# Pacing of the embedding-row gathers on the GpSimd queue

A Trainium2 kernel in raw Bass, reviewed for correctness before it was run.

## The reference

~~~python
import numpy as np
import jax
import jax.numpy as jnp
def _softmax(x, axis=-1):
    return jax.nn.softmax(x, axis=axis)
def _gelu(x):
    return jax.nn.gelu(x, approximate=True)
def _silu(x):
    return jax.nn.silu(x)
def _sigmoid(x):
    return jax.nn.sigmoid(x)
def _layernorm(x, axis=-1, eps=1e-05):
    m = jnp.mean(x, axis=axis, keepdims=True)
    v = jnp.var(x, axis=axis, keepdims=True)
    return (x - m) / jnp.sqrt(v + eps)
def _scatter_add(tgt, idx, src, axis=0):
    return tgt.at[idx].add(src)
def _segment_sum(src, seg, n):
    return jax.ops.segment_sum(src, seg, n)
kernel_name = 'mk_dlrm_tower_d1_rec_r8_b32020'
def setup_inputs(seed: int=0):
    np.random.seed(seed)
    _w = jnp.asarray
    def _rec_inputs():
        import jax
        import jax.numpy as jnp
        _tk = jax.random.key(seed)
        ids = jnp.stack([jax.random.randint(jax.random.fold_in(_tk, 200 + f), (512,), 0, v, jnp.int32) for f, v in enumerate([1000, 125000, 1000, 12500, 12500, 12500, 1000, 12500, 1000, 1250, 125000, 1250, 1250, 1000, 1000, 1250, 1000, 1250, 125000, 1000, 1250, 1000, 12500, 1000, 1000, 1000])], axis=1)
        tbl_0 = 0.05 * jax.random.normal(jax.random.fold_in(_tk, 500 + 0), (1000, 64), jnp.float32)
        tbl_1 = 0.05 * jax.random.normal(jax.random.fold_in(_tk, 500 + 1), (125000, 64), jnp.float32)
        tbl_2 = 0.05 * jax.random.normal(jax.random.fold_in(_tk, 500 + 2), (1000, 64), jnp.float32)
        tbl_3 = 0.05 * jax.random.normal(jax.random.fold_in(_tk, 500 + 3), (12500, 64), jnp.float32)
        tbl_4 = 0.05 * jax.random.normal(jax.random.fold_in(_tk, 500 + 4), (12500, 64), jnp.float32)
        tbl_5 = 0.05 * jax.random.normal(jax.random.fold_in(_tk, 500 + 5), (12500, 64), jnp.float32)
        tbl_6 = 0.05 * jax.random.normal(jax.random.fold_in(_tk, 500 + 6), (1000, 64), jnp.float32)
        tbl_7 = 0.05 * jax.random.normal(jax.random.fold_in(_tk, 500 + 7), (12500, 64), jnp.float32)
        tbl_8 = 0.05 * jax.random.normal(jax.random.fold_in(_tk, 500 + 8), (1000, 64), jnp.float32)
        tbl_9 = 0.05 * jax.random.normal(jax.random.fold_in(_tk, 500 + 9), (1250, 64), jnp.float32)
        tbl_10 = 0.05 * jax.random.normal(jax.random.fold_in(_tk, 500 + 10), (125000, 64), jnp.float32)
        tbl_11 = 0.05 * jax.random.normal(jax.random.fold_in(_tk, 500 + 11), (1250, 64), jnp.float32)
        tbl_12 = 0.05 * jax.random.normal(jax.random.fold_in(_tk, 500 + 12), (1250, 64), jnp.float32)
        tbl_13 = 0.05 * jax.random.normal(jax.random.fold_in(_tk, 500 + 13), (1000, 64), jnp.float32)
        tbl_14 = 0.05 * jax.random.normal(jax.random.fold_in(_tk, 500 + 14), (1000, 64), jnp.float32)
        tbl_15 = 0.05 * jax.random.normal(jax.random.fold_in(_tk, 500 + 15), (1250, 64), jnp.float32)
        tbl_16 = 0.05 * jax.random.normal(jax.random.fold_in(_tk, 500 + 16), (1000, 64), jnp.float32)
        tbl_17 = 0.05 * jax.random.normal(jax.random.fold_in(_tk, 500 + 17), (1250, 64), jnp.float32)
        tbl_18 = 0.05 * jax.random.normal(jax.random.fold_in(_tk, 500 + 18), (125000, 64), jnp.float32)
        tbl_19 = 0.05 * jax.random.normal(jax.random.fold_in(_tk, 500 + 19), (1000, 64), jnp.float32)
        tbl_20 = 0.05 * jax.random.normal(jax.random.fold_in(_tk, 500 + 20), (1250, 64), jnp.float32)
        tbl_21 = 0.05 * jax.random.normal(jax.random.fold_in(_tk, 500 + 21), (1000, 64), jnp.float32)
        tbl_22 = 0.05 * jax.random.normal(jax.random.fold_in(_tk, 500 + 22), (12500, 64), jnp.float32)
        tbl_23 = 0.05 * jax.random.normal(jax.random.fold_in(_tk, 500 + 23), (1000, 64), jnp.float32)
        tbl_24 = 0.05 * jax.random.normal(jax.random.fold_in(_tk, 500 + 24), (1000, 64), jnp.float32)
        tbl_25 = 0.05 * jax.random.normal(jax.random.fold_in(_tk, 500 + 25), (1000, 64), jnp.float32)
        _rk = jax.random.fold_in(_tk, 7)
        r_dense_t = 7.22013e-05 + 1.00017 * jax.random.normal(jax.random.fold_in(_rk, 101), (512, 256), jnp.float32)
        W_top1 = 0.0360844 * jax.random.normal(jax.random.fold_in(_tk, 801), (768, 512), jnp.float32)
        W_top2 = 0.0441942 * jax.random.normal(jax.random.fold_in(_tk, 802), (512, 256), jnp.float32)
        W_top3 = 0.0625 * jax.random.normal(jax.random.fold_in(_tk, 803), (256, 1), jnp.float32)
        b_top1 = jnp.zeros((512,), jnp.float32)
        b_top2 = jnp.zeros((256,), jnp.float32)
        return (r_dense_t, ids, tbl_0, tbl_1, tbl_2, tbl_3, tbl_4, tbl_5, tbl_6, tbl_7, tbl_8, tbl_9, tbl_10, tbl_11, tbl_12, tbl_13, tbl_14, tbl_15, tbl_16, tbl_17, tbl_18, tbl_19, tbl_20, tbl_21, tbl_22, tbl_23, tbl_24, tbl_25, W_top1, b_top1, W_top2, b_top2, W_top3)
    r_dense_t, ids, tbl_0, tbl_1, tbl_2, tbl_3, tbl_4, tbl_5, tbl_6, tbl_7, tbl_8, tbl_9, tbl_10, tbl_11, tbl_12, tbl_13, tbl_14, tbl_15, tbl_16, tbl_17, tbl_18, tbl_19, tbl_20, tbl_21, tbl_22, tbl_23, tbl_24, tbl_25, W_top1, b_top1, W_top2, b_top2, W_top3 = _rec_inputs()
    def _L0_rec_setup():
        import jax, jax.numpy as jnp
        import numpy as np
        EPS = 1e-05
        NI = 33
        TRIL_I, TRIL_J = np.tril_indices(NI, k=-1)
        def layer_norm(x, g, b):
            m = jnp.mean(x, axis=-1, keepdims=True)
            v = jnp.mean(jnp.square(x - m), axis=-1, keepdims=True)
            return (x - m) * jax.lax.rsqrt(v + EPS) * g + b
        key = jax.random.key(seed)
        ks = jax.random.split(key, 8)
        B, D_DENSE, N_SP, D_SP = (4096, 256, 26, 64)
        E, PROJ, MAXD, NFLAT = (128, 32, 512, 528)
        dense_t = jax.random.normal(ks[0], (B, D_DENSE), dtype=jnp.float32)
        sparse_t = jax.random.normal(ks[1], (B, N_SP, D_SP), dtype=jnp.float32)
        Wd = jax.random.normal(ks[2], (E, D_DENSE), dtype=jnp.float32) / np.sqrt(D_DENSE)
        Ws = jax.random.normal(ks[3], (E, D_SP), dtype=jnp.float32) / np.sqrt(D_SP)
        Wsi = jax.random.normal(ks[4], (PROJ, N_SP), dtype=jnp.float32) / np.sqrt(N_SP)
        Wl = jax.random.normal(ks[5], (MAXD, NFLAT), dtype=jnp.float32) / np.sqrt(NFLAT)
        gd = jnp.ones((E,), jnp.float32)
        bd = jnp.zeros((E,), jnp.float32)
        gs = jnp.ones((E,), jnp.float32)
        bs = jnp.zeros((E,), jnp.float32)
        gsi = jnp.ones((PROJ,), jnp.float32)
        bsi = jnp.zeros((PROJ,), jnp.float32)
        gl = jnp.ones((MAXD,), jnp.float32)
        bl = jnp.zeros((MAXD,), jnp.float32)
        return {'dense_t': dense_t, 'sparse_t': sparse_t, 'Wd': Wd, 'gd': gd, 'bd': bd, 'Ws': Ws, 'gs': gs, 'bs': bs, 'Wsi': Wsi, 'gsi': gsi, 'bsi': bsi, 'Wl': Wl, 'gl': gl, 'bl': bl, 'dims_in_use': 384}
    _L0_rec_all = _L0_rec_setup()
    _L0_rec_in = {k: v for k, v in _L0_rec_all.items() if k in ('Wd', 'gd', 'bd', 'Ws', 'gs', 'bs', 'Wsi', 'gsi', 'bsi', 'Wl', 'gl', 'bl')}
    del _L0_rec_all
    return {'r_dense_t': r_dense_t, 'ids': ids, 'tbl_0': tbl_0, 'tbl_1': tbl_1, 'tbl_2': tbl_2, 'tbl_3': tbl_3, 'tbl_4': tbl_4, 'tbl_5': tbl_5, 'tbl_6': tbl_6, 'tbl_7': tbl_7, 'tbl_8': tbl_8, 'tbl_9': tbl_9, 'tbl_10': tbl_10, 'tbl_11': tbl_11, 'tbl_12': tbl_12, 'tbl_13': tbl_13, 'tbl_14': tbl_14, 'tbl_15': tbl_15, 'tbl_16': tbl_16, 'tbl_17': tbl_17, 'tbl_18': tbl_18, 'tbl_19': tbl_19, 'tbl_20': tbl_20, 'tbl_21': tbl_21, 'tbl_22': tbl_22, 'tbl_23': tbl_23, 'tbl_24': tbl_24, 'tbl_25': tbl_25, 'W_top1': W_top1, 'b_top1': b_top1, 'W_top2': W_top2, 'b_top2': b_top2, 'W_top3': W_top3, 'L0_rec_Wd': _L0_rec_in['Wd'], 'L0_rec_gd': _L0_rec_in['gd'], 'L0_rec_bd': _L0_rec_in['bd'], 'L0_rec_Ws': _L0_rec_in['Ws'], 'L0_rec_gs': _L0_rec_in['gs'], 'L0_rec_bs': _L0_rec_in['bs'], 'L0_rec_Wsi': _L0_rec_in['Wsi'], 'L0_rec_gsi': _L0_rec_in['gsi'], 'L0_rec_bsi': _L0_rec_in['bsi'], 'L0_rec_Wl': _L0_rec_in['Wl'], 'L0_rec_gl': _L0_rec_in['gl'], 'L0_rec_bl': _L0_rec_in['bl']}
def reference(r_dense_t, ids, tbl_0, tbl_1, tbl_2, tbl_3, tbl_4, tbl_5, tbl_6, tbl_7, tbl_8, tbl_9, tbl_10, tbl_11, tbl_12, tbl_13, tbl_14, tbl_15, tbl_16, tbl_17, tbl_18, tbl_19, tbl_20, tbl_21, tbl_22, tbl_23, tbl_24, tbl_25, W_top1, b_top1, W_top2, b_top2, W_top3, L0_rec_Wd, L0_rec_gd, L0_rec_bd, L0_rec_Ws, L0_rec_gs, L0_rec_bs, L0_rec_Wsi, L0_rec_gsi, L0_rec_bsi, L0_rec_Wl, L0_rec_gl, L0_rec_bl):
    import jax
    import jax.numpy as jnp
    def _L0_rec_ref(dense_t, sparse_t, Wd, gd, bd, Ws, gs, bs, Wsi, gsi, bsi, Wl, gl, bl, dims_in_use):
        import jax, jax.numpy as jnp
        import numpy as np
        EPS = 1e-05
        NI = 33
        TRIL_I, TRIL_J = np.tril_indices(NI, k=-1)
        def layer_norm(x, g, b):
            m = jnp.mean(x, axis=-1, keepdims=True)
            v = jnp.mean(jnp.square(x - m), axis=-1, keepdims=True)
            return (x - m) * jax.lax.rsqrt(v + EPS) * g + b
        x = layer_norm(dense_t @ Wd.T, gd, bd)
        y = layer_norm(jnp.einsum('bnd,ed->bne', sparse_t, Ws), gs, bs)
        y = jnp.einsum('bne,pn->bep', y, Wsi)
        y = layer_norm(y, gsi, bsi)
        y = jnp.swapaxes(y, 1, 2)
        T = jnp.concatenate([x[:, None, :], y], axis=1)
        Z = jnp.einsum('bnd,bmd->bnm', T, T)
        Zflat = Z[:, TRIL_I, TRIL_J]
        out = layer_norm(Zflat @ Wl.T, gl, bl)
        maxd = out.shape[-1]
        mask = (jnp.arange(maxd) < dims_in_use).astype(out.dtype)
        return out * mask
    e = jnp.stack([tbl_0[ids[:, 0]], tbl_1[ids[:, 1]], tbl_2[ids[:, 2]], tbl_3[ids[:, 3]], tbl_4[ids[:, 4]], tbl_5[ids[:, 5]], tbl_6[ids[:, 6]], tbl_7[ids[:, 7]], tbl_8[ids[:, 8]], tbl_9[ids[:, 9]], tbl_10[ids[:, 10]], tbl_11[ids[:, 11]], tbl_12[ids[:, 12]], tbl_13[ids[:, 13]], tbl_14[ids[:, 14]], tbl_15[ids[:, 15]], tbl_16[ids[:, 16]], tbl_17[ids[:, 17]], tbl_18[ids[:, 18]], tbl_19[ids[:, 19]], tbl_20[ids[:, 20]], tbl_21[ids[:, 21]], tbl_22[ids[:, 22]], tbl_23[ids[:, 23]], tbl_24[ids[:, 24]], tbl_25[ids[:, 25]]], axis=1)
    z = _L0_rec_ref(r_dense_t, e, L0_rec_Wd, L0_rec_gd, L0_rec_bd, L0_rec_Ws, L0_rec_gs, L0_rec_bs, L0_rec_Wsi, L0_rec_gsi, L0_rec_bsi, L0_rec_Wl, L0_rec_gl, L0_rec_bl, 384)
    z = z.reshape(z.shape[0], -1)
    h = jnp.concatenate([z, r_dense_t], axis=1)
    h = jnp.maximum(h @ W_top1 + b_top1, 0.0)
    h = jnp.maximum(h @ W_top2 + b_top2, 0.0)
    y = h @ W_top3
    return y
_drawn_inputs = setup_inputs
def setup_inputs(seed=0):
    import zlib
    import numpy as np
    out = dict(_drawn_inputs(seed))
    spreads = {'b_top1': (0.0, 0.1),
     'b_top2': (0.0, 0.1),
     'L0_rec_gd': (1.0, 0.6),
     'L0_rec_bd': (0.0, 0.8),
     'L0_rec_gs': (1.0, 0.6),
     'L0_rec_bs': (0.0, 0.1),
     'L0_rec_gsi': (1.0, 0.2),
     'L0_rec_bsi': (0.0, 0.1),
     'L0_rec_gl': (1.0, 0.2),
     'L0_rec_bl': (0.0, 0.1)}
    factors = {}
    for name, (base, spread) in spreads.items():
        noise = np.random.default_rng([zlib.crc32(name.encode()), seed]).standard_normal(out[name].shape)
        drawn = base * np.exp(spread * noise) if base else spread * noise
        out[name] = jnp.asarray(drawn.astype(out[name].dtype))
    for name, factor in factors.items():
        out[name] = (out[name] * factor).astype(out[name].dtype)
    return out
~~~

## The kernel before

This version passed the check below.

Parts that the change does not touch are left out, as marked.

~~~python
from contextlib import ExitStack
import numpy as np
import concourse.bass as bass
from concourse import mybir
ALU = mybir.AluOpType
ACT = mybir.ActivationFunctionType
AX = mybir.AxisListType
F32 = mybir.dt.float32
I32 = mybir.dt.int32
P = 128
VOCAB = [1000, 125000, 1000, 12500, 12500, 12500, 1000, 12500, 1000, 1250, 125000, 1250, 1250, 1000,
         1000, 1250, 1000, 1250, 125000, 1000, 1250, 1000, 12500, 1000, 1000, 1000]
NF = len(VOCAB)
D = 64
EW = 128
PR = 32
B = 512
CHUNKS = B // P
HALF = P // 2
TILES = HALF * NF // P
QUARTERS = 4
QB = HALF // QUARTERS
SLOTS = CHUNKS * QUARTERS
SPAN = 6
MAXD = 512
USED = 384
DENSE = 256
H1 = 512
H2 = 256
BANDS = 8
BAND = PR // BANDS
MOMENTS = PR + 2
KU = USED // P
KD = DENSE // P
EPS = 1e-5
def pair_pieces():
    homes = ((0, 0), (1, 0), (2, 0), (3, 0), (4, 0), (3, 80), (2, 96), (1, 112))
    pieces = []
    for band, (t, row) in enumerate(homes):
        pair = BAND * BAND * band
        pieces.append((t, row, band, pair, PR * BAND - pair))
    return pieces
PIECES = pair_pieces()
KZ = 5
SUMS = 64
TALL = SUMS + MOMENTS
MOVES = 16 * (len(PIECES) + 1)
FIRST_READS = [PIECES[band] for band in (0, 1, 7, 2, 6, 3, 5, 4)]
LAST_BY_SP = [PIECES[band] for band in (0, 1, 6, 3, 4)]
LAST_BY_ACT = [PIECES[band] for band in (7, 2, 5)]
def first_sample(t):
    return P * t // NF
def tiles_of(q):
    end = [-(-(q1 + 1) * QB * NF // P) for q1 in range(QUARTERS)]
    begin = end[q - 1] if q else 0
    return begin, end[q] - begin
def mix_parts(q):
    parts = []
    for t in range(TILES):
        lo = max(q * QB, first_sample(t))
        hi = min((q + 1) * QB, (P * (t + 1) - 1) // NF + 1)
        if lo < hi:
            parts.append((t, lo - first_sample(t), lo - q * QB, hi - lo))
    return parts
PACK = {}
for _name, _width in (("eye", P), ("ws", EW), ("wsi", PR), ("gs", 1), ("gd", 1), ("bd", 1),
                      ("gl", USED // P), ("bl", USED // P), ("b1", H1 // P), ("b2", H2 // P), ("w3", H2 // P)):
    _at = max([end for _, end in PACK.values()], default=0)
    PACK[_name] = (_at, _at + _width)
PACKED = max(end for _, end in PACK.values())
PAIR_PACK = {}
for _name, _width in (("gsi_p", KZ), ("gsi_c", KZ), ("bsi_p", KZ), ("bsi_c", KZ), ("gsi_m", 1), ("is_p", KZ * MOMENTS),
                      ("is_c", KZ * MOMENTS)):
    _at = max([end for _, end in PAIR_PACK.values()], default=0)
    PAIR_PACK[_name] = (_at, _at + _width)
PAIR_COLUMNS = max(end for _, end in PAIR_PACK.values())
def tower(nc, table, ids, small, row_w, owner, dense_t, wd_t, pairs, wl, w1, w2, z_dram, s_dram, out):
    with ExitStack() as ctx:
        def sb(name, shape, dt=F32):
            return ctx.enter_context(nc.sbuf_tensor(name, shape, dt))
        def psum(name, shape):
            return ctx.enter_context(nc.psum_tensor(name, shape, F32))
        def sem(name):
            return ctx.enter_context(nc.semaphore(name))
        turn_ps = psum("turn_ps", [P, 512])
        quad_ps = psum("quad_ps", [P, 512])
        mix_ps = psum("mix_ps", [P, 512])
        dots_ps = psum("dots_ps", [P, 512])
        proj_ps = psum("proj_ps", [P, 2, 512])
        o_ps = psum("o_ps", [P, 512])
        o_turn_ps = psum("o_turn_ps", [P, 512])
        dense_ps = [o_ps[:], o_turn_ps[:], o_ps[:], o_turn_ps[:]]
        x_ps = dots_ps
        xsum_ps = dots_ps
        moment_ps = o_ps[0:TALL, :]
        h1_early_ps = [o_turn_ps, o_turn_ps, quad_ps]
        h1_last_ps = [mix_ps[:, 0:P], turn_ps[:, 0:P], proj_ps[:, 0, 0:P], proj_ps[:, 1, 0:P]]
        h2_early_ps = h1_early_ps
        h2_last_ps = [o_ps[:, 0:P], o_turn_ps[:, 0:P]]
        y_early_ps = quad_ps
        y_last_ps = dots_ps[0:1, 0:P]
        proj_last_ps = [turn_ps[:], quad_ps[:]]
        ids_sb = sb("ids_sb", [P, 2, CHUNKS * TILES * 2], I32)
        rows_sb = sb("rows_sb", [P, CHUNKS * TILES * 2], I32)
        e_rows = sb("e_rows", [P, CHUNKS, TILES, 2 * D])
        e_unit = sb("e_unit", [P, TILES, 2 * D])
        e_cols = sb("e_cols", [P, 2, 4 * P])
        e_prod = sb("e_prod", [P, 4 * 2, D])
        var_n = sb("var_n", [P, 8])
        std_n = sb("std_n", [P, 8])
        rstd_n = sb("rstd_n", [P, 8])
        f_sb = sb("f_sb", [P, 2, 2, 512])
        y_sq = sb("y_sq", [P, 2 * QB, PR])
        var_p = sb("var_p", [P, 2 * QB])
        std_p = sb("std_p", [P, 2 * QB])
        rstd_p = sb("rstd_p", [P, 2 * QB])
        feats = sb("feats", [P, 2, 2 * QB, PR + 2])
        z_mine = sb("z_mine", [P, CHUNKS, PR + 1, PR])
        z_pairs = sb("z_pairs", [P, CHUNKS, KZ, 4, PR])
        small_sb = sb("small_sb", [P, PACKED])
        eye_sb, ws_sb, wsi_sb, gs_sb, gd_sb, bd_sb, gl_sb, bl_sb, b1_sb, b2_sb, w3_sb = (
            small_sb[:, begin:end] for begin, end in PACK.values())
        pairs_sb = sb("pairs_sb", [P, PAIR_COLUMNS])
        gsi_p, gsi_c, bsi_p, bsi_c, gsi_m, is_p, is_c = (pairs_sb[:, begin:end] for begin, end in PAIR_PACK.values())
        wl_gain = sb("wl_gain", [P, KZ])
        wl_bias = sb("wl_bias", [P, KZ])
        pick_p = sb("pick_p", [P, KZ, MOMENTS])
        pick_c = sb("pick_c", [P, KZ, MOMENTS])
        pick = sb("pick", [P, KZ, TALL])
        one_w = sb("one_w", [P, KZ])
        moment_w = sb("moment_w", [P, MAXD])
        moment_mean = sb("moment_mean", [P, 1])
        ones = sb("ones", [P, P])
        eps = sb("eps", [P, 1])
        mixw_sb = sb("mixw_sb", [P, TILES, SPAN, PR])
        row_w_sb = sb("row_w_sb", [P, TILES, PR])
        row_w_mean = sb("row_w_mean", [P, TILES])
        owner_sb = sb("owner_sb", [P, TILES, SPAN])
        wsi_mean = sb("wsi_mean", [NF, 1])
        wsi_c = sb("wsi_c", [NF, PR])
        ws_mean = sb("ws_mean", [D, 1])
        ws_c = sb("ws_c", [D, EW])
        ws_rows = sb("ws_rows", [EW, 2, D])
        ws_grows = sb("ws_grows", [EW, D])
        gram = sb("gram", [P, P])
        proj_w = sb("proj_w", [P, EW])
        dense_sb = sb("dense_sb", [P, KD, B])
        wd_sb = sb("wd_sb", [P, KD, EW])
        wd_mean = sb("wd_mean", [P, KD])
        wd_c = sb("wd_c", [P, KD, EW])
        x_sq = sb("x_sq", [P, B])
        x_std = sb("x_std", [P, B])
        x_rstd = sb("x_rstd", [P, B])
        x_unit = sb("x_unit", [P, B])
        x_sb = sb("x_sb", [P, B])
        wl_sb = sb("wl_sb", [P, KZ, MAXD])
        wl_mean = sb("wl_mean", [P, KZ])
        w1_sb = sb("w1_sb", [P, KU + KD, H1])
        w2_sb = sb("w2_sb", [P, H1 // P, H2])
        o_sq = sb("o_sq", [P, MAXD])
        o_var = sb("o_var", [P, 1])
        o_std = sb("o_std", [P, 1])
        o_rstd = sb("o_rstd", [P, 1])
        o_unit = sb("o_unit", [P, USED])
        o_sb = sb("o_sb", [P, KU, B])
        h1_dense = sb("h1_dense", [P, H1 // P, B])
        h1_sb = sb("h1_sb", [P, H1 // P, B])
        h2_sb = sb("h2_sb", [P, H2 // P, B])
        y_out = sb("y_out", [1, B])
        ids_in, small_in, mixw_in, dense_in = sem("ids_in"), sem("small_in"), sem("mixw_in"), sem("dense_in")
        w1_in, wl_in, w2_in, out_done = sem("w1_in"), sem("wl_in"), sem("w2_in"), sem("out_done")
        pairs_in, w1_dense_in = sem("pairs_in"), sem("w1_dense_in")
        gathered = [[sem(f"gathered{chunk}_{q}") for q in range(QUARTERS)] for chunk in range(CHUNKS)]
        rows_ready = sem("rows_ready")
        consts = sem("consts")
        prep_dve, prep_pe, prep_act = sem("prep_dve"), sem("prep_pe"), sem("prep_act")
        turned, cols_ready, quad_done, var_ready, std_ready, unit_ready = (
            sem(n) for n in ("turned", "cols_ready", "quad_done", "var_ready", "std_ready", "unit_ready"))
        mixed, f_ready, projected, sq_ready, ssq_ready, stdp_ready = (
            sem(n) for n in ("mixed", "f_ready", "projected", "sq_ready", "ssq_ready", "stdp_ready"))
        y_ready, x_placed, dotted, z_saved, z_moved = (
            sem(n) for n in ("y_ready", "x_placed", "dotted", "z_saved", "z_moved"))
        z_last_in = [sem(f"z_last_in{t}") for t in range(KZ)]
        z_last_out, s_last_out = sem("z_last_out"), sem("s_last_out")
        chain = sem("chain")
        prod_done, rstdn_done, rstdp_done = (sem(n) for n in ("prod_done", "rstdn_done", "rstdp_done"))
        xsum_done, xsum_saved, pick_ready, moment_done, moment_saved, moment_ready = (
            sem(n) for n in ("xsum_done", "xsum_saved", "pick_ready", "moment_done", "moment_saved", "moment_ready"))
        o_done, osq_done, ostd_done, orstd_done, o_scaled, o_turned, o_saved, x_ready = (
            sem(n) for n in ("o_done", "osq_done", "ostd_done", "orstd_done", "o_scaled", "o_turned",
                             "o_saved", "x_ready"))
        wl_summed, z_out = sem("wl_summed"), sem("z_out")
        dense_done, dense_saved, wl_mean_ready, wl_ready, o_saved_dve = (
            sem(n) for n in ("dense_done", "dense_saved", "wl_mean_ready", "wl_ready", "o_saved_dve"))
        h1_done, h1_ready, h2_done, h2_ready, h2_ready_dve, top_done, y_done = (
            sem(n) for n in ("h1_done", "h1_ready", "h2_done", "h2_ready", "h2_ready_dve", "top_done", "y_done"))
        early_done, early_added, h1_early_ready, h2_early_done, h2_early_ready, top_early_done, y_early_done = (
            sem(n) for n in ("early_done", "early_added", "h1_early_ready", "h2_early_done", "h2_early_ready",
                             "top_early_done", "y_early_done"))
        block = ctx.enter_context(nc.Block())
        def place(s):
            return s // QUARTERS, s % QUARTERS
        def wait(eng, semaphore, count):
            if not isinstance(count, int) or count > 0:
                eng.wait_ge(semaphore, count)
        def is_last(chunk):
            return isinstance(chunk, int) and chunk == CHUNKS - 1
        def at_end(chunk):
            return chunk >= CHUNKS - 2
        def o_turned_to(chunk, j):
            if at_end(chunk) and j == KU - 1:
                return dots_ps[:, 0:P]
            return o_turn_ps[:, P * j:P * (j + 1)]
        def proj_of(s, ab):
            return proj_last_ps[ab] if s == SLOTS - 1 else proj_ps[:, ab, :]
        def samples(chunk):
            return slice(P * chunk, P * (chunk + 1))
        def read_piece(eng, chunk, piece, semaphore):
            t, row, band, pair, number = piece
            eng.dma_start(z_pairs[row:row + number, chunk, t, :, :],
                          z_dram[chunk, band, :, :].rearrange("(k p) (c g) -> (p c) k g", k=4, g=PR)[pair:pair + number, :, :]
                          ).then_inc(semaphore, 16)
        def read_moments(eng, chunk, semaphore):
            eng.dma_start(z_pairs[SUMS:SUMS + PR, chunk, KZ - 1, :, :], s_dram[chunk, :, :].rearrange("(k p) g -> p k g", k=4)
                          ).then_inc(semaphore, 16)
        @block.sync
        def _(sp):
            sp.dma_start(ids_sb[:], ids).then_inc(ids_in, 16)
            sp.dma_start(small_sb[:], small).then_inc(small_in, 16)
            sp.dma_start(wd_sb[:], wd_t).then_inc(dense_in, 16)
            sp.dma_start(dense_sb[:], dense_t).then_inc(dense_in, 16)
            sp.dma_start(w1_sb[:, KU:KU + KD, :], w1[:, KU:KU + KD, :]).then_inc(w1_dense_in, 16)
            sp.dma_start(row_w_sb[:], row_w).then_inc(mixw_in, 16)
            sp.dma_start(owner_sb[:], owner).then_inc(mixw_in, 16)
            sp.dma_start(pairs_sb[:], pairs).then_inc(pairs_in, 16)
            for q in range(3):
                sp.wait_ge(gathered[0][q], 32 * tiles_of(q)[1])
                begin, end = q * KZ // 3, (q + 1) * KZ // 3
                sp.dma_start(wl_sb[:, begin:end, :], wl[:, begin:end, :]).then_inc(wl_in, 16)
            sp.wait_ge(gathered[0][3], 32 * tiles_of(3)[1])
            sp.dma_start(w1_sb[:, 0:KU, :], w1[:, 0:KU, :]).then_inc(w1_in, 16)
            sp.dma_start(w2_sb[:], w2).then_inc(w2_in, 16)
            def write_z(chunk):
                sp.wait_ge(z_saved, chunk * QUARTERS + QUARTERS)
                mine = z_mine[:, bass.ds(chunk, 1), :, :]
                sp.dma_start(z_dram[bass.ds(chunk, 1), :, :, :].rearrange("s b p n -> p (s b) n"),
                             mine[:, :, 1:PR + 1, :].rearrange("p s (b c) g -> p (s b) (c g)", b=BANDS)).then_inc(z_out, 16)
                sp.dma_start(s_dram[bass.ds(chunk, 1), :, :].rearrange("s p g -> p (s g)"),
                             mine[:, :, 0, :].rearrange("p s g -> p (s g)")).then_inc(z_out, 16)
                sp.wait_ge(z_out, chunk * 32 + 32)
            def read_z(chunk):
                for piece in FIRST_READS:
                    read_piece(sp, chunk, piece, z_moved)
                read_moments(sp, chunk, z_moved)
            for chunk in range(CHUNKS - 1):
                write_z(chunk)
                read_z(chunk)
            last = CHUNKS - 1
            sp.wait_ge(z_saved, SLOTS)
            sp.dma_start(z_dram[last, :, :, :].rearrange("b p n -> p b n"),
                         z_mine[:, last, 1:PR + 1, :].rearrange("p (b c) g -> p b (c g)", b=BANDS)).then_inc(z_last_out, 16)
            sp.dma_start(s_dram[last, :, :], z_mine[:, last, 0, :]).then_inc(s_last_out, 16)
            sp.wait_ge(z_last_out, 16)
            for piece in LAST_BY_SP:
                read_piece(sp, last, piece, z_last_in[piece[0]])
            sp.wait_ge(s_last_out, 16)
            read_moments(sp, last, z_last_in[KZ - 1])
            sp.wait_ge(y_early_done, 1)
            sp.wait_ge(y_done, 1)
            sp.dma_start(out, y_out[:]).then_inc(out_done, 16)
            sp.wait_ge(out_done, 16)
        @block.gpsimd
        def _(pool):
            pool.memset(ones[:], 1.0).then_inc(consts, 1)
            pool.memset(eps[:], EPS).then_inc(consts, 1)
            pool.memset(gram[:], 0.0).then_inc(consts, 1)
            pool.memset(proj_w[:], 0.0).then_inc(consts, 1)
            pool.memset(feats[:, :, :, 0], 1.0).then_inc(consts, 1)
            pool.wait_ge(rows_ready, 1)
            def after_round(i):
                if i >= 2:
                    pool.wait_ge(dotted, i - 1)
                elif i >= 0:
                    pool.wait_ge(mixed, i + 1)
                    pool.wait_ge(gathered[0][i + 1], 32 * tiles_of(i + 1)[1])
            for chunk in range(CHUNKS):
                for q in range(QUARTERS):
                    after_round(chunk * QUARTERS + q - 2)
                    t0, nt = tiles_of(q)
                    for t in range(t0, t0 + nt):
                        for ab in range(2):
                            col = (chunk * TILES + t) * 2 + ab
                            pool.indirect_dma_start(
                                out=e_rows[:, chunk, t, D * ab:D * (ab + 1)], out_offset=None, in_=table,
                                in_offset=bass.IndirectOffsetOnAxis(ap=rows_sb[:, col:col + 1], axis=0),
                            ).then_inc(gathered[chunk][q], 16)
        @block.tensor
        def _(pe):
            pe.wait_ge(small_in, 16)
            pe.wait_ge(consts, 5)
            pe.wait_ge(prep_dve, 2)
            pe.matmul(quad_ps[:, 0:PR], ones[0:NF, :], wsi_c[:], start=True, stop=True).then_inc(prep_pe, 1)
            pe.transpose(turn_ps[:, 0:D], ws_c[:], eye_sb[0:D, 0:D]).then_inc(prep_pe, 1)
            pe.wait_ge(prep_act, 2)
            pe.matmul(mix_ps[:, 0:D], ws_rows[:].rearrange("p a d -> p (a d)"), ws_rows[:, 0, :], start=True,
                      stop=True).then_inc(prep_pe, 1)
            pe.wait_ge(prep_act, 3)
            pe.transpose(o_turn_ps[0:D, 0:EW], ws_grows[:], eye_sb).then_inc(prep_pe, 1)
            pe.wait_ge(dense_in, 32)
            pe.wait_ge(prep_dve, 3)
            for j in range(KD):
                mm = pe.matmul(x_ps[:], wd_c[:, j, :], dense_sb[:, j, :], start=(j == 0), stop=(j == KD - 1))
            mm.then_inc(prep_pe, 1)
            def top_dense(j):
                if j >= 2:
                    pe.wait_ge(dense_saved, j - 1)
                for c in range(KD):
                    mm = pe.matmul(dense_ps[j], w1_sb[:, KU + c, P * j:P * (j + 1)], dense_sb[:, c, :],
                                   start=(c == 0), stop=(c == KD - 1))
                mm.then_inc(dense_done, 1)
            pe.wait_ge(w1_dense_in, 16)
            top_dense(0)
            pe.wait_ge(prep_act, 6)
            pe.matmul(proj_ps[:, 1, :], ones[:], x_sq[:], start=True, stop=True).then_inc(prep_pe, 1)
            def sum_x():
                pe.wait_ge(x_ready, 1)
                pe.matmul(xsum_ps[:], ones[:], x_sb[:], start=True, stop=True).then_inc(xsum_done, 1)
            def weigh_moments(first, number):
                pe.wait_ge(wl_in, 16 * 3)
                pe.wait_ge(pick_ready, 1)
                pe.wait_ge(dense_saved, H1 // P)
                for c in range(first, first + number):
                    mm = pe.matmul(moment_ps, pick[:, c, :], wl_sb[:, c, :], start=(c == 0), stop=(c == KZ - 1))
                if first + number == KZ:
                    mm.then_inc(moment_done, 1)
            def turn(s):
                chunk, q = place(s)
                t0, nt = tiles_of(q)
                pe.wait_ge(gathered[chunk][q], 32 * nt)
                wait(pe, cols_ready, s)
                for t in range(nt):
                    mm = pe.transpose(turn_ps[:, P * t:P * (t + 1)], e_rows[:, chunk, t0 + t, :], eye_sb)
                mm.then_inc(turned, 1)
            def mix(s):
                _, q = place(s)
                pe.wait_ge(unit_ready, s + 1)
                wait(pe, f_ready, 2 * s)
                for n, (t, lo, at, number) in enumerate(mix_parts(q)):
                    mm = pe.matmul(mix_ps[:, PR * at:PR * (at + number)], e_unit[:, t, :],
                                   mixw_sb[:, t, lo:lo + number, :].rearrange("k b p -> k (b p)"),
                                   start=(n == 0), stop=(n == len(mix_parts(q)) - 1), skip_group_check=True)
                mm.then_inc(mixed, 1)
            def quad(s):
                _, q = place(s)
                _, nt = tiles_of(q)
                pe.wait_ge(cols_ready, s + 1)
                wait(pe, var_ready, s)
                for t in range(nt):
                    mm = pe.matmul(quad_ps[:, P * t:P * (t + 1)], e_cols[:, q % 2, P * t:P * (t + 1)], gram[:],
                                   start=True, stop=True)
                mm.then_inc(quad_done, 1)
            def dots(s):
                _, q = place(s)
                if s == 0:
                    pe.wait_ge(xsum_saved, 1)
                pe.wait_ge(y_ready, 2 * s + 2)
                pe.wait_ge(x_placed, s + 1)
                wait(pe, z_saved, s)
                for g in range(2 * QB // 4):
                    for k in range(4):
                        f = feats[:, q % 2, 4 * g + k, :]
                        mm = pe.matmul(dots_ps[PR * k:PR * (k + 1), (PR + 1) * g:(PR + 1) * (g + 1)], f[:, 2:PR + 2],
                                       f[:, 0:PR + 1], start=True, stop=True)
                mm.then_inc(dotted, 1)
            def project(s, ab):
                _, q = place(s)
                if s < SLOTS - 1:
                    wait(pe, y_ready, 2 * s - 1 + ab)
                pe.wait_ge(f_ready, 2 * s + ab + 1)
                pe.matmul(proj_of(s, ab), proj_w[:], f_sb[:, q % 2, ab, :], start=True,
                          stop=True).then_inc(projected, 1)
            def linear(chunk, part=range(KZ)):
                pe.wait_ge(wl_ready, KZ)
                pe.wait_ge(moment_ready, 1)
                wait(pe, o_scaled, chunk)
                if not is_last(chunk):
                    pe.wait_ge(z_moved, chunk * MOVES + MOVES)
                for c in part:
                    if is_last(chunk):
                        pe.wait_ge(z_last_in[c], 16 * 2 if c else 16)
                    tall = TALL if c == KZ - 1 else P
                    mm = pe.matmul(o_ps[:], z_pairs[0:tall, chunk, c, :, :].rearrange("p k g -> p (k g)"),
                                   wl_sb[0:tall, c, :], start=(c == 0), stop=(c == KZ - 1))
                    if c == KZ - 1:
                        mm.then_inc(o_done, 1)
            def turn_o(chunk):
                pe.wait_ge(o_scaled, chunk + 1)
                wait(pe, o_saved, chunk)
                wait(pe, h2_early_ready, min(chunk, CHUNKS - 2))
                if at_end(chunk):
                    pe.wait_ge(z_saved, SLOTS)
                    wait(pe, o_saved_dve, chunk - CHUNKS + 2)
                for j in range(KU):
                    mm = pe.transpose(o_turned_to(chunk, j), o_unit[:, P * j:P * (j + 1)], eye_sb)
                mm.then_inc(o_turned, 1)
            def o_is_saved(chunk):
                pe.wait_ge(w1_in, 16)
                pe.wait_ge(o_saved, chunk + 1)
                if at_end(chunk):
                    pe.wait_ge(o_saved_dve, chunk - CHUNKS + 3)
            def top_1_early(chunk, part):
                o_is_saved(chunk)
                for j in part:
                    for c in range(KU):
                        mm = pe.matmul(h1_early_ps[chunk][:, P * j:P * (j + 1)], w1_sb[:, c, P * j:P * (j + 1)],
                                       o_sb[:, c, samples(chunk)], start=(c == 0), stop=(c == KU - 1))
                    if j == H1 // P - 1:
                        mm.then_inc(early_done, 1)
            def top_2_early(chunk, part):
                pe.wait_ge(w2_in, 16)
                pe.wait_ge(h1_early_ready, chunk + 1)
                for c in part:
                    for j in range(H2 // P):
                        mm = pe.matmul(h2_early_ps[chunk][:, P * j:P * (j + 1)], w2_sb[:, c, P * j:P * (j + 1)],
                                       h1_sb[:, c, samples(chunk)], start=(c == 0 and j == 0),
                                       stop=(c == H1 // P - 1), skip_group_check=True)
                    if c == H1 // P - 1:
                        mm.then_inc(h2_early_done, 1)
            def dense_last():
                for j in range(H1 // P):
                    pe.matmul(h1_last_ps[j], eye_sb, h1_dense[:, j, samples(CHUNKS - 1)], start=True, stop=False)
            def top_1_last():
                o_is_saved(CHUNKS - 1)
                for j in range(H1 // P):
                    for c in range(KU):
                        mm = pe.matmul(h1_last_ps[j], w1_sb[:, c, P * j:P * (j + 1)], o_sb[:, c, samples(CHUNKS - 1)],
                                       start=False, stop=(c == KU - 1))
                    mm.then_inc(h1_done, 1)
            def top_2_last():
                for c in range(H1 // P):
                    pe.wait_ge(h1_ready, c + 1)
                    for j in range(H2 // P):
                        mm = pe.matmul(h2_last_ps[j], w2_sb[:, c, P * j:P * (j + 1)], h1_sb[:, c, samples(CHUNKS - 1)],
                                       start=(c == 0), stop=(c == H1 // P - 1))
                        if c == H1 // P - 1:
                            mm.then_inc(h2_done, 1)
            def top_3(to, first, number):
                at = slice(P * first, P * (first + number))
                for c in range(H2 // P):
                    mm = pe.matmul(to, w3_sb[:, c:c + 1], h2_sb[:, c, at], start=(c == 0), stop=(c == H2 // P - 1))
                return mm
            for i in range(SLOTS - 1):
                turn(i)
                if i >= 1:
                    project(i - 1, 0)
                quad(i)
                if i >= 1:
                    project(i - 1, 1)
                if i == 3:
                    top_dense(3)
                if i in (7, 11):
                    linear(i // 4 - 1, range(0, 1))
                if i in (8, 12):
                    turn_o(i // 4 - 2)
                if i in (9, 13):
                    top_1_early(i // 4 - 2, range(2, 3))
                if i in (10, 14):
# ... lines 468 to 516 left out
        def _(act):
# ... lines 518 to 521 left out
            for half in range(2):
                for ab in range(2):
                    last = act.copy(f_sb[D:P, half, ab, :].rearrange("p (b q) -> p b q", q=PR),
                                    quad_ps[D:P, 0:PR].unsqueeze(1).to_broadcast([P - D, QB, PR]))
            last.then_inc(prep_act, 1)
# ... lines 527 to 543 left out
            save_dense(0)
            def square(s, ab):
                wait(act, ssq_ready, 2 * (s - 1) + ab + 1)
                act.wait_ge(projected, 2 * s + ab + 1)
                act.activation(y_sq[:, QB * ab:QB * (ab + 1), :].rearrange("p b q -> p (b q)"),
                               proj_of(s, ab), ACT.Square).then_inc(sq_ready, 1)
            def save_cols(s):
                _, q = place(s)
                _, nt = tiles_of(q)
                act.wait_ge(turned, s + 1)
                wait(act, quad_done, s - 1)
                act.copy(e_cols[:, q % 2, 0:P * nt], turn_ps[:, 0:P * nt]).then_inc(cols_ready, 1)
            def save_f(s):
                _, q = place(s)
                act.wait_ge(mixed, s + 1)
                wait(act, projected, 2 * s - 2)
                for ab in range(2):
                    act.copy(f_sb[0:D, q % 2, ab, :], mix_ps[D * ab:D * (ab + 1), :]).then_inc(f_ready, 1)
            def root_n(s):
                act.wait_ge(var_ready, s + 1)
# ... lines 564 to 567 left out
            def place_x(s):
                chunk, q = place(s)
                act.wait_ge(x_ready, 1)
                wait(act, dotted, s - 1)
                x = x_sb[:].rearrange("p (s k q a i) -> p s k q a i", s=CHUNKS, k=4, q=QUARTERS, a=2)
                for ab in range(2):
                    src = x[:, bass.ds(chunk, 1), :, q, ab, :].rearrange("p s k i -> p (s i) k")
                    last = act.copy(feats[:, q % 2, QB * ab:QB * (ab + 1), 1].rearrange("p (i k) -> p i k", k=4), src)
                last.then_inc(x_placed, 1)
            def save_z(s):
                chunk, q = place(s)
                act.wait_ge(dotted, s + 1)
                n = 2 * QB // 4
                act.copy(z_mine[:, bass.ds(chunk, 1), :, n * q:n * (q + 1)].rearrange("p s c g -> p (s c) g"),
# ... lines 582 to 693 left out
        def _(dve):
# ... lines 695 to 714 left out
            link(centre(row_w_sb[:], row_w_sb[:], row_w_mean[:], PR))
            for q in range(QUARTERS):
                t0, nt = tiles_of(q)
                wide = [P, nt, SPAN, PR]
                dve.tensor_tensor(mixw_sb[:, t0:t0 + nt, :, :], row_w_sb[:, t0:t0 + nt, :].unsqueeze(2).to_broadcast(wide),
                                  owner_sb[:, t0:t0 + nt, :].unsqueeze(3).to_broadcast(wide), ALU.mult)
            def norm_x():
                dve.wait_ge(prep_act, 7)
                link(dve.reciprocal(x_rstd[:], x_std[:]))
                link(dve.tensor_tensor(x_unit[:], x_ps[:], x_rstd[:], ALU.mult))
                dve.tensor_scalar(x_sb[:], x_unit[:], gd_sb[:, 0:1], bd_sb[:, 0:1], ALU.mult,
                                  ALU.add).then_inc(x_ready, 1)
            def variance_p(s, ab):
                wait(dve, stdp_ready, s)
                dve.wait_ge(sq_ready, 2 * s + ab + 1)
                dve.tensor_reduce(var_p[:, QB * ab:QB * (ab + 1)], y_sq[:, QB * ab:QB * (ab + 1), :], AX.X,
                                  ALU.add).then_inc(ssq_ready, 1)
            def variance_n(s):
                chunk, q = place(s)
                t0, nt = tiles_of(q)
                dve.wait_ge(quad_done, s + 1)
                wait(dve, std_ready, s)
                dve.wait_ge(gathered[chunk][q], 32 * nt)
                dve.tensor_tensor(e_prod[:, 0:2 * nt, :].rearrange("p a d -> p (a d)"), quad_ps[:, 0:P * nt],
                                  e_rows[:, chunk, t0:t0 + nt, :].rearrange("p t d -> p (t d)"), ALU.mult).then_inc(prod_done, 1)
                dve.wait_ge(prod_done, s + 1)
                dve.tensor_reduce(var_n[:, 0:2 * nt], e_prod[:, 0:2 * nt, :], AX.X, ALU.add).then_inc(var_ready, 1)
# ... lines 742 to 744 left out
            def norm_p(s):
                _, q = place(s)
                wide = [P, QB, PR]
                dve.wait_ge(rstdp_done, s + 1)
                wait(dve, dotted, s - 1)
                for ab in range(2):
                    dve.tensor_tensor(feats[:, q % 2, QB * ab:QB * (ab + 1), 2:PR + 2],
                                      proj_of(s, ab).rearrange("p (b q) -> p b q", q=PR),
                                      rstd_p[:, QB * ab:QB * (ab + 1)].unsqueeze(2).to_broadcast(wide),
                                      ALU.mult).then_inc(y_ready, 1)
            def norm_n(s):
                chunk, q = place(s)
                t0, nt = tiles_of(q)
                dve.wait_ge(std_ready, s + 1)
                dve.reciprocal(rstd_n[:], std_n[:]).then_inc(rstdn_done, 1)
                dve.wait_ge(rstdn_done, s + 1)
                wait(dve, mixed, s - QUARTERS + 1 + (q < QUARTERS - 1))
                dve.tensor_tensor(e_unit[:, t0:t0 + nt, :].rearrange("p t (a d) -> p (t a) d", d=D),
                                  e_rows[:, chunk, t0:t0 + nt, :].rearrange("p t (a d) -> p (t a) d", d=D),
                                  rstd_n[:, 0:2 * nt].unsqueeze(2).to_broadcast([P, 2 * nt, D]),
                                  ALU.mult).then_inc(unit_ready, 1)
# ... lines 766 to 803 left out
            def save_z(s):
                chunk, q = place(s)
                dve.wait_ge(dotted, s + 1)
                n = 2 * QB // 4
                dve.tensor_copy(z_mine[:, chunk, :, n * q:n * (q + 1)],
# ... lines 809 to 853 left out
def kernel(**inputs):
# ... lines 855 to 859 left out
    def columns(v):
        return np.ascontiguousarray(v.reshape(-1, P).T)
    order = np.arange(B).reshape(CHUNKS, 2, QUARTERS, QB // 4, 4).transpose(0, 4, 2, 1, 3).reshape(-1)
    small = np.zeros((P, PACKED), np.float32)
    def put(name, v):
# ... lines 865 to 918 left out
    args = [nc.dram_tensor(f"{name}_dram", v.shape, mybir.dt.from_np(v.dtype), kind="ExternalInput").ap()
            for name, v in arrays.items()]
    args.append(nc.dram_tensor("z_dram", (CHUNKS, BANDS, P, BAND * PR), F32).ap())
    args.append(nc.dram_tensor("s_dram", (CHUNKS, P, PR), F32).ap())
    args.append(nc.dram_tensor("out_dram", (1, B), F32, kind="ExternalOutput").ap())
# ... lines 924 to 929 left out
~~~

## The change

The gathers on the GpSimd queue were throttled per round by the progress of the matrix pipeline, through `dotted`, `mixed` and the semaphores of the first chunk. The new version lets the gathers pace themselves. At most `FLIGHT` of them are outstanding, and before each new one the queue waits for the oldest in its list. Gathering then no longer depends on compute progress, and the DMA engines do not receive a long burst of indirect transfers.

~~~diff
--- before.py
+++ after.py
@@ -32,8 +32,9 @@
 MOMENTS = PR + 2
 KU = USED // P
 KD = DENSE // P
 EPS = 1e-5
+FLIGHT = 2
 def pair_pieces():
     homes = ((0, 0), (1, 0), (2, 0), (3, 0), (4, 0), (3, 80), (2, 96), (1, 112))
     pieces = []
     for band, (t, row) in enumerate(homes):
@@ -276,25 +277,22 @@
             pool.memset(gram[:], 0.0).then_inc(consts, 1)
             pool.memset(proj_w[:], 0.0).then_inc(consts, 1)
             pool.memset(feats[:, :, :, 0], 1.0).then_inc(consts, 1)
             pool.wait_ge(rows_ready, 1)
-            def after_round(i):
-                if i >= 2:
-                    pool.wait_ge(dotted, i - 1)
-                elif i >= 0:
-                    pool.wait_ge(mixed, i + 1)
-                    pool.wait_ge(gathered[0][i + 1], 32 * tiles_of(i + 1)[1])
+            in_flight = []
             for chunk in range(CHUNKS):
                 for q in range(QUARTERS):
-                    after_round(chunk * QUARTERS + q - 2)
                     t0, nt = tiles_of(q)
                     for t in range(t0, t0 + nt):
                         for ab in range(2):
+                            if len(in_flight) == FLIGHT:
+                                pool.wait_ge(*in_flight.pop(0))
                             col = (chunk * TILES + t) * 2 + ab
                             pool.indirect_dma_start(
                                 out=e_rows[:, chunk, t, D * ab:D * (ab + 1)], out_offset=None, in_=table,
                                 in_offset=bass.IndirectOffsetOnAxis(ap=rows_sb[:, col:col + 1], axis=0),
                             ).then_inc(gathered[chunk][q], 16)
+                            in_flight.append((gathered[chunk][q], 16 * (2 * (t - t0) + ab + 1)))
         @block.tensor
         def _(pe):
             pe.wait_ge(small_in, 16)
             pe.wait_ge(consts, 5)
~~~

## The check

The check is the build for the chip, then a run in the instruction-level simulator with its race detector on. The run must end, and the outputs must be finite and agree with the reference within bounds. The ways it can end:

A. it passes
B. a data race: two accesses to the same memory (SBUF, PSUM or DRAM) that nothing orders, a PSUM bank conflict among them
C. a semaphore race: a wait that different increments can meet, or an increment or clear that is not ordered with a wait and can change what the wait sees
D. deadlock or hang: instructions wait on each other for ever, whether the build finds the cycle, the simulator stops, or the run times out
E. NaN or inf turns up in an output or on the way
F. wrong values: finite, but they differ from the reference by more than the check allows
G. a read of memory that was never written or still holds another tile's data, or an access out of bounds
H. the build refuses the kernel: no space, an operand or instruction that the hardware rules do not allow, or a check of the builder such as low-precision accumulation
I. the chip stops the program with an error

## The review, before the run

The change touches only the GpSimd block: the waits between gathers, not their destinations, indices or completion increments.

**Data hazards on `e_rows`.** The tile is `[P, CHUNKS, TILES, 2 * D]`, and each gather writes its own slice `e_rows[:, chunk, t, D * ab:D * (ab + 1)]`. No slice is written twice, so dropping the waits on `dotted` and `mixed` exposes no write-after-read. Those waits were throttles only. Safe.

**Readers.** `turn` has `pe.wait_ge(gathered[chunk][q], 32 * nt)`, and `variance_n` waits for the same count. `norm_n` follows through `std_ready`. With 2·nt gathers of 16 each, 32·nt is the full total and needs every increment. The SP loads that wait on `gathered[0][q]` also use the full total. Safe.

**Counts.** TILES = 64·26/128 = 13, and `tiles_of` gives 4, 3, 3, 3 tiles. That is 8, 6, 6, 6 gathers per chunk and 104 in all. The recorded threshold `16 * (2 * (t - t0) + ab + 1)` runs 16..128 in quarter 0 and 16..96 in the others, which agrees with issue order within a quarter. The pop crosses quarters correctly: the first gather of quarter 1 waits for `gathered[0][0]` at 112, the second at 128. The last two gathers are never popped, but the PE and DVE wait for them.

**Deadlock.** Between gathers GpSimd now waits only on its own earlier DMAs, which need nothing further. SP and PE wait on totals that are always reached. No cycle.

**Meaning of the new waits.** This is the least trusted place. All gathers of one (chunk, q) increment one semaphore, and two are in flight when `pool.wait_ge(*in_flight.pop(0))` runs. Take the third gather of chunk 0, quarter 0. Gathers 0 and 1 are both outstanding on `gathered[0][0]`, each worth 16, and the wait is for 16.

That 16 can come from gather 0, from gather 1, or from a mixture of their per-engine increments. The Trainium skill's page "DMA: Bandwidth & Descriptors" says a DMA's 16 counts come from engines finishing independently. It adds that with two DMAs in flight on one semaphore, the earlier one's threshold can pass before that one has landed. It asks for one semaphore per in-flight slot. Sharing the GpSimd queue does not give completion order.

The pattern repeats. Of 102 popped waits, only the 15 that name a quarter's last gather ask for a full total. The other 87 ask for a partial count while a later gather on the same semaphore is outstanding. An example is 112 with gathers 6 and 7 both open.

The old code never did this: its gather wait was `32 * tiles_of(i + 1)[1]`, the full total. The same care shows in `z_last_out` and `s_last_out`, two semaphores for two consecutive SP writes that are waited on separately.

The consequence for values is nil. A wait met early only lets another gather into flight, and consumers still wait for full totals. So wrong values or stale reads are unlikely. A detector that checks which increments can satisfy a wait should still object at the first such wait. The remaining way to pass is that it treats DMAs of one software queue as completing in order.

**Other points.** `FLIGHT` is a module constant and `in_flight` is an ordinary list at build time. `wait_ge(*pair)` passes a semaphore and an integer. `rows_sb` is still guarded by `pool.wait_ge(rows_ready, 1)`. The `consts` increments are unchanged at five. No PSUM access, shape, dtype or arithmetic changes.

A: 17%, B: 4%, C: 73%, D: 2%, E: 0.5%, F: 1%, G: 1%, H: 1%, I: 0.5%

Forecast: C

## The result

The version failed with a semaphore race.

~~~text
SemaphoreRace: Pool (I-139) waits for semaphore $110 gathered0_0 >= 16, which can be met by Pool (I-133) (incremented it to 16) and also by Pool (I-136) (incremented it to 32): on hardware the wait may pass after either.
~~~

## The repair

A later version passed the same check. Against the failing version:

~~~diff
--- before.py
+++ after.py
@@ -27,19 +27,18 @@
 DENSE = 256
 H1 = 512
 H2 = 256
 BANDS = 8
 BAND = PR // BANDS
 MOMENTS = PR + 2
 KU = USED // P
 KD = DENSE // P
 EPS = 1e-5
-FLIGHT = 2
 def pair_pieces():
     homes = ((0, 0), (1, 0), (2, 0), (3, 0), (4, 0), (3, 80), (2, 96), (1, 112))
     pieces = []
     for band, (t, row) in enumerate(homes):
         pair = BAND * BAND * band
         pieces.append((t, row, band, pair, PR * BAND - pair))
     return pieces
 PIECES = pair_pieces()
 KZ = 5
@@ -165,19 +164,20 @@
         o_unit = sb("o_unit", [P, USED])
         o_sb = sb("o_sb", [P, KU, B])
         h1_dense = sb("h1_dense", [P, H1 // P, B])
         h1_sb = sb("h1_sb", [P, H1 // P, B])
         h2_sb = sb("h2_sb", [P, H2 // P, B])
         y_out = sb("y_out", [1, B])
         ids_in, small_in, mixw_in, dense_in = sem("ids_in"), sem("small_in"), sem("mixw_in"), sem("dense_in")
         w1_in, wl_in, w2_in, out_done = sem("w1_in"), sem("wl_in"), sem("w2_in"), sem("out_done")
         pairs_in, w1_dense_in = sem("pairs_in"), sem("w1_dense_in")
-        gathered = [[sem(f"gathered{chunk}_{q}") for q in range(QUARTERS)] for chunk in range(CHUNKS)]
+        gathered = [[[sem(f"gathered{chunk}_{q}_{ab}") for ab in range(2)] for q in range(QUARTERS)]
+                    for chunk in range(CHUNKS)]
         rows_ready = sem("rows_ready")
         consts = sem("consts")
         prep_dve, prep_pe, prep_act = sem("prep_dve"), sem("prep_pe"), sem("prep_act")
         turned, cols_ready, quad_done, var_ready, std_ready, unit_ready = (
             sem(n) for n in ("turned", "cols_ready", "quad_done", "var_ready", "std_ready", "unit_ready"))
         mixed, f_ready, projected, sq_ready, ssq_ready, stdp_ready = (
             sem(n) for n in ("mixed", "f_ready", "projected", "sq_ready", "ssq_ready", "stdp_ready"))
         y_ready, x_placed, dotted, z_saved, z_moved = (
             sem(n) for n in ("y_ready", "x_placed", "dotted", "z_saved", "z_moved"))
@@ -195,18 +195,21 @@
             sem(n) for n in ("dense_done", "dense_saved", "wl_mean_ready", "wl_ready", "o_saved_dve"))
         h1_done, h1_ready, h2_done, h2_ready, h2_ready_dve, top_done, y_done = (
             sem(n) for n in ("h1_done", "h1_ready", "h2_done", "h2_ready", "h2_ready_dve", "top_done", "y_done"))
         early_done, early_added, h1_early_ready, h2_early_done, h2_early_ready, top_early_done, y_early_done = (
             sem(n) for n in ("early_done", "early_added", "h1_early_ready", "h2_early_done", "h2_early_ready",
                              "top_early_done", "y_early_done"))
         block = ctx.enter_context(nc.Block())
         def place(s):
             return s // QUARTERS, s % QUARTERS
+        def rows_landed(eng, chunk, q):
+            for ab in range(2):
+                eng.wait_ge(gathered[chunk][q][ab], 16 * tiles_of(q)[1])
         def wait(eng, semaphore, count):
             if not isinstance(count, int) or count > 0:
                 eng.wait_ge(semaphore, count)
         def is_last(chunk):
             return isinstance(chunk, int) and chunk == CHUNKS - 1
         def at_end(chunk):
             return chunk >= CHUNKS - 2
         def o_turned_to(chunk, j):
             if at_end(chunk) and j == KU - 1:
@@ -229,22 +232,22 @@
             sp.dma_start(ids_sb[:], ids).then_inc(ids_in, 16)
             sp.dma_start(small_sb[:], small).then_inc(small_in, 16)
             sp.dma_start(wd_sb[:], wd_t).then_inc(dense_in, 16)
             sp.dma_start(dense_sb[:], dense_t).then_inc(dense_in, 16)
             sp.dma_start(w1_sb[:, KU:KU + KD, :], w1[:, KU:KU + KD, :]).then_inc(w1_dense_in, 16)
             sp.dma_start(row_w_sb[:], row_w).then_inc(mixw_in, 16)
             sp.dma_start(owner_sb[:], owner).then_inc(mixw_in, 16)
             sp.dma_start(pairs_sb[:], pairs).then_inc(pairs_in, 16)
             for q in range(3):
-                sp.wait_ge(gathered[0][q], 32 * tiles_of(q)[1])
+                rows_landed(sp, 0, q)
                 begin, end = q * KZ // 3, (q + 1) * KZ // 3
                 sp.dma_start(wl_sb[:, begin:end, :], wl[:, begin:end, :]).then_inc(wl_in, 16)
-            sp.wait_ge(gathered[0][3], 32 * tiles_of(3)[1])
+            rows_landed(sp, 0, 3)
             sp.dma_start(w1_sb[:, 0:KU, :], w1[:, 0:KU, :]).then_inc(w1_in, 16)
             sp.dma_start(w2_sb[:], w2).then_inc(w2_in, 16)
             def write_z(chunk):
                 sp.wait_ge(z_saved, chunk * QUARTERS + QUARTERS)
                 mine = z_mine[:, bass.ds(chunk, 1), :, :]
                 sp.dma_start(z_dram[bass.ds(chunk, 1), :, :, :].rearrange("s b p n -> p (s b) n"),
                              mine[:, :, 1:PR + 1, :].rearrange("p s (b c) g -> p (s b) (c g)", b=BANDS)).then_inc(z_out, 16)
                 sp.dma_start(s_dram[bass.ds(chunk, 1), :, :].rearrange("s p g -> p (s g)"),
                              mine[:, :, 0, :].rearrange("p s g -> p (s g)")).then_inc(z_out, 16)
@@ -272,32 +275,36 @@
             sp.wait_ge(out_done, 16)
         @block.gpsimd
         def _(pool):
             pool.memset(ones[:], 1.0).then_inc(consts, 1)
             pool.memset(eps[:], EPS).then_inc(consts, 1)
             pool.memset(gram[:], 0.0).then_inc(consts, 1)
             pool.memset(proj_w[:], 0.0).then_inc(consts, 1)
             pool.memset(feats[:, :, :, 0], 1.0).then_inc(consts, 1)
             pool.wait_ge(rows_ready, 1)
-            in_flight = []
+            def second_last_landed(s, t, ab):
+                chunk, q = place(s)
+                if t > tiles_of(q)[0]:
+                    pool.wait_ge(gathered[chunk][q][ab], 16 * (t - tiles_of(q)[0]))
+                elif s > 0:
+                    chunk, q = place(s - 1)
+                    pool.wait_ge(gathered[chunk][q][ab], 16 * tiles_of(q)[1])
             for chunk in range(CHUNKS):
                 for q in range(QUARTERS):
                     t0, nt = tiles_of(q)
                     for t in range(t0, t0 + nt):
                         for ab in range(2):
-                            if len(in_flight) == FLIGHT:
-                                pool.wait_ge(*in_flight.pop(0))
+                            second_last_landed(chunk * QUARTERS + q, t, ab)
                             col = (chunk * TILES + t) * 2 + ab
                             pool.indirect_dma_start(
                                 out=e_rows[:, chunk, t, D * ab:D * (ab + 1)], out_offset=None, in_=table,
                                 in_offset=bass.IndirectOffsetOnAxis(ap=rows_sb[:, col:col + 1], axis=0),
-                            ).then_inc(gathered[chunk][q], 16)
-                            in_flight.append((gathered[chunk][q], 16 * (2 * (t - t0) + ab + 1)))
+                            ).then_inc(gathered[chunk][q][ab], 16)
         @block.tensor
         def _(pe):
             pe.wait_ge(small_in, 16)
             pe.wait_ge(consts, 5)
             pe.wait_ge(prep_dve, 2)
             pe.matmul(quad_ps[:, 0:PR], ones[0:NF, :], wsi_c[:], start=True, stop=True).then_inc(prep_pe, 1)
             pe.transpose(turn_ps[:, 0:D], ws_c[:], eye_sb[0:D, 0:D]).then_inc(prep_pe, 1)
             pe.wait_ge(prep_act, 2)
             pe.matmul(mix_ps[:, 0:D], ws_rows[:].rearrange("p a d -> p (a d)"), ws_rows[:, 0, :], start=True,
@@ -328,19 +335,19 @@
                 pe.wait_ge(pick_ready, 1)
                 pe.wait_ge(dense_saved, H1 // P)
                 for c in range(first, first + number):
                     mm = pe.matmul(moment_ps, pick[:, c, :], wl_sb[:, c, :], start=(c == 0), stop=(c == KZ - 1))
                 if first + number == KZ:
                     mm.then_inc(moment_done, 1)
             def turn(s):
                 chunk, q = place(s)
                 t0, nt = tiles_of(q)
-                pe.wait_ge(gathered[chunk][q], 32 * nt)
+                rows_landed(pe, chunk, q)
                 wait(pe, cols_ready, s)
                 for t in range(nt):
                     mm = pe.transpose(turn_ps[:, P * t:P * (t + 1)], e_rows[:, chunk, t0 + t, :], eye_sb)
                 mm.then_inc(turned, 1)
             def mix(s):
                 _, q = place(s)
                 pe.wait_ge(unit_ready, s + 1)
                 wait(pe, f_ready, 2 * s)
                 for n, (t, lo, at, number) in enumerate(mix_parts(q)):
@@ -726,19 +733,19 @@
                 wait(dve, stdp_ready, s)
                 dve.wait_ge(sq_ready, 2 * s + ab + 1)
                 dve.tensor_reduce(var_p[:, QB * ab:QB * (ab + 1)], y_sq[:, QB * ab:QB * (ab + 1), :], AX.X,
                                   ALU.add).then_inc(ssq_ready, 1)
             def variance_n(s):
                 chunk, q = place(s)
                 t0, nt = tiles_of(q)
                 dve.wait_ge(quad_done, s + 1)
                 wait(dve, std_ready, s)
-                dve.wait_ge(gathered[chunk][q], 32 * nt)
+                rows_landed(dve, chunk, q)
                 dve.tensor_tensor(e_prod[:, 0:2 * nt, :].rearrange("p a d -> p (a d)"), quad_ps[:, 0:P * nt],
                                   e_rows[:, chunk, t0:t0 + nt, :].rearrange("p t d -> p (t d)"), ALU.mult).then_inc(prod_done, 1)
                 dve.wait_ge(prod_done, s + 1)
                 dve.tensor_reduce(var_n[:, 0:2 * nt], e_prod[:, 0:2 * nt, :], AX.X, ALU.add).then_inc(var_ready, 1)
             def invert_p(s):
                 dve.wait_ge(stdp_ready, s + 1)
                 dve.reciprocal(rstd_p[:], std_p[:]).then_inc(rstdp_done, 1)
             def norm_p(s):
                 _, q = place(s)
~~~

## Which parts matter

Each of these was run through the same check:

- the repair without its part at lines 36 to 36 (from `FLIGHT = 2`) of the failing version: passed the check

## Why

**The fault.** All gathers of one (chunk, q) increment one semaphore, `).then_inc(gathered[chunk][q], 16)`. The new pacing lets two of them be outstanding (`if len(in_flight) == FLIGHT:` with `FLIGHT = 2`) and then waits for the older one. It names that one only by a running count, `16 * (2 * (t - t0) + ab + 1)`. A count says how many increments have arrived, not which gather sent them.

**How the message arises.** In chunk 0, quarter 0, `tiles_of(0)` begins at tile 0.
- The first gather (t = 0, ab = 0) records `gathered[0][0]` with 16, and the second (ab = 1) records 32. No earlier gather is waited for before either, because the list holds fewer than two entries.
- Before the third gather (t = 1, ab = 0) the list is full, so `pool.wait_ge(*in_flight.pop(0))` waits for 16.
- Both earlier gathers are then in flight on that semaphore and nothing orders their completions.

The threshold 16 is recorded only for a quarter's first gather. The wait on `gathered0_0 >= 16` in the message is therefore the one before the third gather. I-133 raises the semaphore to 16 and I-136 raises it to 32, so they are the first two gathers. Either completion can satisfy the wait.

The shape recurs. Of the 102 popped waits, 15 name the last gather of a quarter and ask for the full total. The other 87 ask for a partial total while the next gather on the same semaphore is also out. The report shows only one of them, so what the checker would say of the rest is not run.

**What removes it.** Two groups of lines in the repair work together.
- Each quarter gets two semaphores, indexed by `ab`, and the increment becomes `).then_inc(gathered[chunk][q][ab], 16)`. Consecutive gathers alternate between the two.
- `second_last_landed` runs before each gather. Within a quarter it waits on the gather's own `ab` semaphore for `16 * (t - tiles_of(q)[0])`. Exactly `t - tiles_of(q)[0]` gathers, of 16 increments each, have been issued on that semaphore, so the wait needs every increment issued so far. At the first tile of a later quarter it waits for the previous quarter's full total, `16 * tiles_of(q)[1]`, on the same `ab`.

A semaphore thus never has two gathers in flight at a wait, and each wait has one meaning. The depth is still two: before gather n, gather n − 2 must have landed. This cures the ambiguity and does not merely hide it.

`rows_landed` and its uses in SP, `turn` and `variance_n` follow from the split. `gathered[chunk][q]` is now a list of two, and each semaphore ends at 16·nt where the single one ended at 32·nt. The consumers' old waits had asked for the full total and were sound. Leaving these lines out was not run.

Removing `FLIGHT = 2` has nothing to do with the cure: the repair without that part passed. The repaired code no longer uses the name.

**Not settled.** No run shows the failing version's output values. By the code they should be right: each gather writes its own slice of `e_rows`, and every consumer shown waits for the full total, itself or through `variance_n`.

## On a chip

The Trainium skill's page "DMA: Bandwidth & Descriptors" says that a DMA's 16 increments come from engines finishing independently, and that two DMAs in flight on one semaphore can satisfy the earlier one's threshold before it has landed, so the ambiguity is real on a chip. Here, by the code, the likely harm is only looser pacing, for example a third gather issued while the first two are both unfinished, because consumers wait for full totals and no `e_rows` slice is reused. No chip run is shown.

## The review in hindsight

The forecast was right and the review named the very wait in the message. The deciding step was to ask what the new wait means and not only whether its count is reached: "That 16 can come from gather 0, from gather 1, or from a mixture of their per-engine increments." It worked this out on the third gather of chunk 0, quarter 0, which is where the threshold 16 on `gathered0_0` is used.

It also kept apart two questions that are easily merged. The counts do agree with issue order, and the values are probably safe, yet the wait is still ambiguous. The contrast with the old full-total wait `32 * tiles_of(i + 1)[1]` supported the point.

The route to a pass that it left open was a checker that treats one software queue as completing in order. The message closes that route. No real flaw appears in the argument.

## What to carry to other kernels

When a change paces DMAs by waiting for the oldest of several in flight, list for each wait every DMA that may still be incrementing that semaphore. If the threshold is less than the total issued so far, a later DMA that is in flight beside the earlier one can satisfy it, and issue order on one queue does not help. Give each in-flight slot its own semaphore, so that every wait asks for all that was issued on it. Do this even where the wait only throttles and no data depends on it, since the checker objected here all the same.
